# A change to a kernel

A Trainium2 kernel in raw Bass. Each change is traced through the code before it is run; then its result is given, and at the end why.

## The inputs

From the reference program:

~~~python
kernel_name = 'mk_gnn_preln_d1_gnn_r32_a22cc9'
_drawn_inputs = setup_inputs
def setup_inputs(seed: int=0):
    np.random.seed(seed)
    _w = jnp.asarray
    def _rec_inputs():
        import jax
        import jax.numpy as jnp
        _gk = jax.random.key(seed)
        x = -0.000202 + 1 * jax.random.normal(jax.random.fold_in(_gk, 1), (50000, 128), jnp.float32)
        src = jax.random.randint(jax.random.fold_in(_gk, 2), (25000,), 0, 50000, jnp.int32)
        dst = jnp.minimum((50000 * jax.random.uniform(jax.random.fold_in(_gk, 3), (25000,)) ** 2.0).astype(jnp.int32), 49999)
        _o = jnp.argsort(dst, stable=True)
        src = src[_o]
        dst = dst[_o]
        edge_weight = jax.random.uniform(jax.random.fold_in(_gk, 12), (25000,), jnp.float32, 0.0, 0.999998)
        return (x, src, dst, edge_weight)
    x, src, dst, edge_weight = _rec_inputs()
    def _L0_gnn_setup():
        import jax, jax.numpy as jnp
        import numpy as np
        N, E, H = (50000, 25000, 128)
        LN_EPS = 1e-05
        def layer_norm(x, gamma, beta):
            mu = jnp.mean(x, axis=-1, keepdims=True)
            var = jnp.mean((x - mu) ** 2, axis=-1, keepdims=True)
            return (x - mu) * jax.lax.rsqrt(var + LN_EPS) * gamma + beta
        key = jax.random.key(seed)
        ks = jax.random.split(key, 8)
        sc = 1.0 / np.sqrt(2 * H)
        return {'x': jax.random.normal(ks[0], (N, H), dtype=jnp.float32), 'edge_index': jax.random.randint(ks[1], (2, E), 0, N, dtype=jnp.int64), 'edge_weights': jax.random.uniform(ks[2], (E,), dtype=jnp.float32), 'msg_w': jax.random.normal(ks[3], (2 * H, H), dtype=jnp.float32) * sc, 'msg_b': jnp.zeros((H,), jnp.float32), 'msg_g': jnp.ones((H,), jnp.float32), 'msg_beta': jnp.zeros((H,), jnp.float32), 'upd_w': jax.random.normal(ks[4], (2 * H, H), dtype=jnp.float32) * sc, 'upd_b': jnp.zeros((H,), jnp.float32), 'upd_g': jnp.ones((H,), jnp.float32), 'upd_beta': jnp.zeros((H,), jnp.float32), 'gate_w': jax.random.normal(ks[5], (H, 1), dtype=jnp.float32) / np.sqrt(H), 'gate_b': jnp.zeros((1,), jnp.float32)}
    _L0_gnn_all = _L0_gnn_setup()
    _L0_gnn_in = {k: v for k, v in _L0_gnn_all.items() if k in ('msg_w', 'msg_b', 'msg_g', 'msg_beta', 'upd_w', 'upd_b', 'upd_g', 'upd_beta', 'gate_w', 'gate_b')}
    del _L0_gnn_all
    return {'x': x, 'src': src, 'dst': dst, 'edge_weight': edge_weight, 'L0_gnn_msg_w': _L0_gnn_in['msg_w'], 'L0_gnn_msg_b': _L0_gnn_in['msg_b'], 'L0_gnn_msg_g': _L0_gnn_in['msg_g'], 'L0_gnn_msg_beta': _L0_gnn_in['msg_beta'], 'L0_gnn_upd_w': _L0_gnn_in['upd_w'], 'L0_gnn_upd_b': _L0_gnn_in['upd_b'], 'L0_gnn_upd_g': _L0_gnn_in['upd_g'], 'L0_gnn_upd_beta': _L0_gnn_in['upd_beta'], 'L0_gnn_gate_w': _L0_gnn_in['gate_w'], 'L0_gnn_gate_b': _L0_gnn_in['gate_b']}
def setup_inputs(seed=0):
    import zlib
    import numpy as np
    out = dict(_drawn_inputs(seed))
    spreads = {'L0_gnn_msg_b': (0.0, 0.659),
     'L0_gnn_msg_g': (1.0, 0.6),
     'L0_gnn_msg_beta': (0.0, 0.8),
     'L0_gnn_upd_b': (0.0, 0.1),
     'L0_gnn_upd_g': (1.0, 0.2),
     'L0_gnn_upd_beta': (0.0, 0.276)}
    factors = {}
    for name, (base, spread) in spreads.items():
        noise = np.random.default_rng([zlib.crc32(name.encode()), seed]).standard_normal(out[name].shape)
        drawn = base * np.exp(spread * noise) if base else spread * noise
        out[name] = jnp.asarray(drawn.astype(out[name].dtype))
    for name, factor in factors.items():
        out[name] = (out[name] * factor).astype(out[name].dtype)
    return out
~~~

## The kernel

This version passes the check below. Parts that the changes do not touch are left out, as marked.

~~~python
from contextlib import ExitStack
import concourse.bass as bass
from concourse import mybir
N, E, H = 50000, 25000, 128
P = 128
G = 4
NG = -(-N // (P * G))
LAST_BASE = N - P * G
J = 196
EG = J // G
EPAD = P * J
FULL = E // J
REST = E - FULL * J
# ... lines 14 to 30 stand in the diff
class Group:
    def __init__(self, at, turn=None, un=0, bases=None):
        self.at, self.turn, self.un, self.bases = at, turn, un, bases
    def back(self, k):
        return Group(self.at - k, self.turn, self.un, self.bases)
    def times(self, c, d=0):
        return c * self.at + d if self.turn is None else self.turn * (c * self.un) + (c * self.at + d)
    def rounds(self, c, d=0, ring=4):
        a = c * (self.at // ring) + d
        return a if self.turn is None else self.turn * (c * self.un // ring) + a
class Steps:
# ... lines 42 to 45 left out
    def mark(self, ins):
        self.n += 1
        assert self.n <= self.per
# ... lines 49 to 51 left out
    def after(self, eng, g, n=None):
        eng.wait_ge(self.sem, g.times(self.per, self.per if n is None else n))
def run_steps(eng, step, n_groups, skew, lead, un, first=0, beside=None, until=None):
    turns = ((n_groups - 1 if until is None else until) - lead) // un
    stop = lead + turns * un
    for s in range(first, lead):
        step(Group(s))
    with eng.Fori(0, turns) as i:
        bases = {}
        for u in range(un):
            step(Group(lead + u, i, un, bases))
    for s in range(stop, n_groups + skew):
        step(Group(s))
        if beside is not None and s >= n_groups:
            beside(Group(s - n_groups))
def straight_steps(step, n_groups, skew, first, beside=None):
    for s in range(first, n_groups + skew):
# ... lines 69 to 74 stand in the diff
    return g.turn is not None or g.at >= n
def build(nc, x, src, dst, edge_weight, msg_w, msg_b, msg_g, msg_beta, upd_w, upd_b, upd_g, upd_beta,
          gate_w, gate_b, out):
    ctx = ExitStack()
    nc.disable_value_cache = True
    with ctx:
        def sb(name, shape, dt=f32):
            return ctx.enter_context(nc.sbuf_tensor(name, shape, dt))
        def sem(name):
            return ctx.enter_context(nc.semaphore(name))
# ... lines 85 to 97 left out
        acc = sb("acc", [P, 4, G, H])
        at_ = sb("at", [P, 2, G * H])
        xload = sb("xload", [P, XS, G, H])
# ... lines 101 to 104 left out
        be_msg = sb("be_msg", [P, H])
# ... lines 106 to 120 left out
        mv = sb("mv", [P, 4, 16, 2])
# ... lines 122 to 135 left out
        src_i = sb("src_i", [P, J], i32)
        cont_wb = sb("cont_wb", [P, 2 * J])
        dst_i = cont_wb[:, 0:J].bitcast(i32)
        w_f = cont_wb[:, J:2 * J]
        gidx = sb("gidx", [P, J], i32)
        sidx = sb("sidx", [P, J], i32)
# ... lines 142 to 145 left out
        prep = acc[:, :, :, :].rearrange("p a b c -> p (a b c)")
        def pre(i, n=J):
            return prep[:, i * (J + 4):i * (J + 4) + n]
        ones_j, run_f, run_b, is_last, cnt, viol, dst_f, is_first, ok = (pre(i) for i in range(9))
        cont = pre(9, J + 1)
# ... lines 151 to 157 left out
        h_dst = xload
        TAIL_SLOT = EG - RING
# ... lines 160 to 164 left out
        spare = ring[:, EPAD:EPAD + 5 * J + 8].bitcast(i32)
        rank_i = spare[:, 0:J]
        rec = spare[:, J:5 * J]
        stage_r, stage_e = spare[:, 5 * J:5 * J + 1], spare[:, 5 * J + 4:5 * J + 8]
        pt = ctx.enter_context(nc.psum_tensor("pt", [P, 2, G * H], f32))
        pm = ctx.enter_context(nc.psum_tensor("pm", [P, G, H], f32))
        pa = ctx.enter_context(nc.psum_tensor("pa", [P, G * H], f32))
        py = ctx.enter_context(nc.psum_tensor("py", [P, 2, G, 2 * H], f32))
# ... lines 173 to 188 left out
        s_x = [sem(f"x_loaded{i}") for i in range(XS)]
# ... lines 190 to 218 left out
        ed = stages("edge", {**common, "stats": 4, "h": 2, "ht": 1, "flip": 2,
                             "gamma_m": 1,
                             "gate": 2,
                             "rest": 1,
                             "msgw": 1,
                             "sum": G,
# ... lines 225 to 230 left out
        def slot(g, part, n=G):
            a = (g.at % RING) * 2 * G * H + part * G * H
            return rows4(ring[:, a:a + n * H])
        def one_mark(L, eng, g, ins):
            L.begin(eng, g)
            L.mark(ins)
        def row_stats(L, g, rows, at):
            for m in range(rows.shape[1]):
                last = nc.vector.bn_stats(st[:, g.at % 4, at + m, :], rows[:, m, :])
            return last
        def aggregate(L, g, n):
            for m in range(n):
                last = nc.vector.bn_aggr(mv[:, (g.at + 1) % 4, m, :], st[:, g.at % 4, m, :])
# ... lines 244 to 263 left out
        def minus_mean(dve, d, g, n, factor=-1.0):
            d["rstd"].after(dve, g.back(-1))
            s4 = (g.at + 1) % 4
            one_mark(d["nb"], dve, g, nc.vector.scalar_tensor_tensor(
                nb[:, s4, 0:n], mv[:, s4, 0:n, 0], factor, rs[:, s4, 0:n], ALU.mult, ALU.mult))
        def h_rows(g, dest, rows, at):
            s4 = (g.at + 1) % 4
            for m in range(rows.shape[1]):
                last = nc.scalar.activation(dest[:, m, :], rows[:, m, :], ACT.Relu, bias=nb[:, s4, at + m:at + m + 1],
                                            scale=rs[:, s4, at + m:at + m + 1])
            return last
        def squares(prod, slot, at, n=G, j=0, scale=float(H) ** -0.5):
            for k in range(n):
                last = nc.scalar.activation(junk[:, j, k, :], prod[:, k, 0:H], ACT.Square, scale=scale,
                                            accum_out=mv[:, slot, at + k, 1:2])
            return last
        def post(act, d, g, slot, at, n=G, scale=float(H) ** -0.5):
            d["upd"].after(act, g)
            squares(py[:, g.at % 2], slot, at, n, 0, scale)
            one_mark(d["post"], act, g, nc.scalar.activation(ge[:, g.at % 2, 0:n], py[:, g.at % 2, 0:n, H], ACT.Exp,
                                                             scale=-1.0))
        def gates(act, g, which):
            L, b = ed["gate"], g.at % 4
            if which == 0:
                ed["post"].after(act, g)
                L.begin(act, g)
                L.mark(nc.scalar.activation(e1[:, b, :], ge[:, g.at % 2, :], ACT.Ln, bias=1.0))
            else:
                L.wait()
                L.mark(nc.scalar.activation(gt[:, b, :], e1[:, b, :], ACT.Exp, scale=-1.0))
        def gated_relu(act, d, g, n=G, first=0, done=True):
            if first == 0:
                d["beta"].after(act, g)
            for k in range(first, n):
                last = nc.scalar.activation(t_buf[:, g.at % 4, k, :], t_buf[:, g.at % 4, k, :], ACT.Relu,
                                            scale=gt[:, g.at % 4, k:k + 1])
            if done:
                one_mark(d["relu"], act, g, last)
        def gain(dve, d, g, which, n=G):
# ... lines 303 to 313 left out
        def mix_row(g, k, h, xr, dest):
            return nc.vector.scalar_tensor_tensor(dest[:, k, :], h[:, k, :], omg[:, g.at % 4, k:k + 1], xr[:, k, :],
                                                  ALU.mult, ALU.add)
        def over_rows(v, n=G):
            return v[:, :].unsqueeze(1).to_broadcast([P, n, H])
        def by_std(t, prod, slot, at, row, op=ALU.mult, n=G, before_last=None):
            for k in range(n):
                if k == n - 1 and before_last is not None:
                    before_last()
                last = nc.vector.scalar_tensor_tensor(t[:, k, :], prod[:, k, 0:H], rs[:, slot, at + k:at + k + 1],
                                                      row[:, :], ALU.mult, op)
            return last
# ... lines 326 to 334 left out
        def _(sp):
            sp.wait_ge(s_memset, 1)
            def edge_column(dest, a, landed):
                for lo, hi in ((0, WIDE), (WIDE, FULL)):
                    sp.dma_start(dest[lo:hi, :], a[lo * J:hi * J].rearrange("(p j) -> p j", j=J)).then_inc(landed, 16)
# ... lines 340 to 348 left out
            def node_step(s):
                if live(s, NG):
                    if beyond(s, XS):
                        nd["mix"].after(sp, s.back(XS))
                    sp.dma_start(xload[:, s.at % XS], rows(x, s)).then_inc(s_x[s.at % XS], 16)
# ... lines 354 to 360 left out
                if s.turn is not None and s.at in (lead + 1, lead + 5):
                    i = (s.at - lead) // 4
                    sp.wait_ge(s_bounced[i], s.turn * (G * 16) + G * 16)
                    sp.dma_start(staged_dram[bass.ds(s.turn * (2 * P) + i * P, P), :], bounce[i]).then_inc(s_staged[i], 16)
# ... lines 365 to 374 left out
            def edge_step(g):
                ed["sum"].after(sp, g)
                c = g.times(G)
                v = sums_v[:, c:c + G, :] if g.turn is None else sums_v[:, bass.ds(c, G), :]
                sp.dma_start(v, acc[:, g.at % 4]).then_inc(s_sums[g.at % 4], 16)
                i = g.at - 3 - (DIRECT - RING)
                if g.turn is None and 0 <= i < STAGED:
                    q = i + DIRECT
                    ed["mix"].after(sp, Group(q - RING))
# ... lines 384 to 387 left out
                    sp.dma_start(slot(Group(q), 1), staged_dram[i * P:(i + 1) * P, :].rearrange("p (k h) -> p k h", k=G)
                                 ).then_inc(s_reload[i % 4], 16)
            run_steps(sp, edge_step, EG, 0, DIRECT - RING + 3 + STAGED, 4)
            for i in range(4):
                sp.wait_ge(s_st[i], 16 * len(range(i, NG, 4)))
                sp.wait_ge(s_sums[i], 16 * len(range(i, EG, 4)))
                sp.wait_ge(s_scat[i], 16 * G * len(range(i, EG, 4)))
            sp.wait_ge(s_to, 16)
        @block.gpsimd
        def _(pool):
# ... lines 398 to 400 left out
            nc.gpsimd.iota(tidx[:, 2:3], [[0, 1]], base=0, channel_multiplier=J).then_inc(s_const, 1)
            pool.wait_ge(s_const, 1)
            nc.gpsimd.affine_select(out=ident[:, :], in_=ones[:, :], compare_op=ALU.is_equal, fill=0.0, base=0,
# ... lines 404 to 408 left out
            pool.wait_ge(s_prep, FLAG)
            unordered = pool.value_load(flag_i[0:1, 0:1], min_val=0, max_val=1)
            with pool.If(unordered > 0):
# ... lines 412 to 414 left out
                with pool.Fori(0, J) as t:
# ... lines 416 to 424 left out
                pool.dma_start(rec[:, :], sorted_dram.rearrange("(p j) c -> p (j c)", j=J)).then_inc(s_back, 16)
# ... lines 426 to 428 left out
            if_tail = dict(bounds_check=pool.to_reg(N - 1), oob_is_err=False)
            def gather(dest, rows, idx, s):
                pool.indirect_dma_start(out=dest, out_offset=None, in_=rows,
                                        in_offset=bass.IndirectOffsetOnAxis(ap=idx, axis=0),
                                        **(if_tail if rows is x else {})).then_inc(s, 16)
# ... lines 434 to 436 left out
            def gather_src(g, k):
# ... lines 438 to 440 left out
                gather(slot(Group(g), 0)[:, k, :], x, src_i[:, c:c + 1], s_gsrc[g % 4])
            def gather_dst(g, k):
# ... lines 443 to 445 left out
                gather(slot(Group(g), 1)[:, k, :], x, gidx[:, c:c + 1], s_gdst[g % 4])
            pool.wait_ge(s_prep, BORDERS2)
# ... lines 448 to 451 left out
            pool.wait_ge(s_prep, TARGETS)
# ... lines 453 to 455 left out
            for g in range(NG):
                if 30 <= g < 30 + 4 * STAGED:
# ... lines 458 to 461 left out
                    gather(bounce[i % 2][:, k * H:(k + 1) * H], x, gidx[:, c:c + 1], s_bounced[i % 2])
# ... lines 463 to 467 left out
                nd["mix"].after(pool, Group(g))
            assert done == len(prefetch) and bounced == STAGED * G
            for g in range(AHEAD):
                ed["h"].after(pool, Group(g), 1)
                for k in range(G):
                    gather_src(g + RING, k)
            refills = [(part, g, k) for g in range(RING, EG)
                       for part in (((gather_src,) if g >= RING + AHEAD else ()) + ((gather_dst,) if g < DIRECT else ()))
# ... lines 476 to 478 left out
            pool.wait_ge(s_prep, INDICES)
            refilled = 0
            for g in range(EG):
                if g == EG - 2:
                    for i in range(4):
# ... lines 484 to 490 stand in the diff
                upto = min(len(refills), (g + 1) * len(refills) // REFILLED + 1)
                for part, q, k in refills[refilled:upto]:
                    if k == 0 and part is gather_src:
                        ed["h"].after(pool, Group(q - RING), 1)
                    elif k == 0:
                        ed["mix"].after(pool, Group(q - RING))
                    assert q - RING <= g + (AHEAD if part is gather_src else 0)
# ... lines 498 to 505 left out
        def _(dve):
            prep_n = [0]
            def link(ins):
                prep_n[0] += 1
                ins.then_inc(s_prep, 1)
                dve.wait_ge(s_prep, prep_n[0])
# ... lines 512 to 514 left out
            nc.vector.memset(cont[:, :], 0.0)
            nc.vector.memset(mv[:, :, :, :], 1.0)
            link(nc.vector.memset(ones_j, 1.0))
            dve.wait_ge(s_dst, 3 * 16)
            dve.wait_ge(s_const, 2)
            def node_rows(s):
                g = s.back(4)
                fin, new = live(g, NG), live(s, NG)
                if fin:
                    gain(dve, nd, g, 0)
                if new:
                    dve.wait_ge(s_x[s.at % XS], s.rounds(16, 16, XS))
                    L = nd["stats"]
                    row_stats(L, s, xload[:, s.at % XS, 0:1], 0)
                if fin:
                    gain(dve, nd, g, 1)
                if new:
                    row_stats(L, s, xload[:, s.at % XS, 1:2], 1)
                if fin:
                    gain(dve, nd, g, 2)
                if live(s.back(1), NG):
                    minus_mean(dve, nd, s.back(1), G)
                if new:
                    L.begin(dve, s)
                    L.mark(row_stats(L, s, xload[:, s.at % XS, 2:4], 2))
                if fin:
                    if beyond(g, 4):
                        dve.wait_ge(s_st[g.at % 4], g.rounds(16))
                    nd["rstd"].after(dve, s)
                    one_mark(nd["gamma"], dve, g, by_std(t_buf[:, g.at % 4], py[:, g.at % 2], s.at % 4, G, g_upd, ALU.mult, G,
                                                         L.wait if new else None))
                elif new:
# ... lines 547 to 549 left out
                if fin:
                    nd["gain"].after(dve, g)
                    for k in range(G):
                        last = mix_row(g, k, hrow[:, g.at % 4], xload[:, g.at % XS], o[:, g.at % 4])
                    one_mark(nd["mix"], dve, g, last)
# ... lines 555 to 562 left out
            def border_columns():
                link(nc.vector.tensor_copy(dst_f, dst_i[:, :]))
                nc.vector.tensor_scalar(dbf, ones[:, :], dst_f[:, 0:1], None, ALU.mult)
                link(nc.vector.tensor_scalar(dbl, ones[:, :], dst_f[:, J - 1:J], None, ALU.mult))
            border_columns()
            assert prep_n[0] == BORDERS1, prep_n
            nc.vector.tensor_tensor(viol[:, 0:J - 1], dst_f[:, 0:J - 1], dst_f[:, 1:J], ALU.is_gt)
            link(nc.vector.memset(viol[:, J - 1:J], 0.0))
            link(nc.vector.reduce_sum(col[:, 0:1], viol, AX.X))
            dve.wait_ge(s_prep_pe, 1)
            link(nc.vector.scalar_tensor_tensor(scr, pm[:, 0, :], dst_f[:, J - 1:J], below[:, :],
                                                ALU.is_lt, ALU.mult, accum_out=col[:, 1:2]))
            link(nc.vector.tensor_tensor(col[:, 2:3], col[:, 0:1], col[:, 1:2], ALU.add))
            assert prep_n[0] == VIOLATIONS, prep_n
            dve.wait_ge(s_prep_pe, 2)
            link(nc.vector.tensor_scalar(flag_i[0:1, 0:1], pm[0:1, 2, 0:1], 1.0, None, ALU.min))
            assert prep_n[0] == FLAG, prep_n
            unordered = dve.value_load(flag_i[0:1, 0:1], min_val=0, max_val=1)
            with dve.If(unordered > 0):
                fall = [0]
                def flink(ins, n=None):
                    fall[0] += 1
                    ins.then_inc(s_fall, 1)
                    dve.wait_ge(s_fall, fall[0] if n is None else n)
                nc.vector.memset(keys[:, E:EPAD], float(NO_NODE))
# ... lines 588 to 590 left out
                key_cols = keys[:, :].rearrange("p (q j) -> p q j", j=J)
                half = EPAD // 2
                with dve.Fori(0, J) as t:
                    d = dst_f[:, bass.ds(t, 1)]
                    for m in range(2):
                        nc.vector.tensor_scalar(smaller[:, m * half:(m + 1) * half], keys[:, m * half:(m + 1) * half], d, None,
                                                ALU.is_lt, ALU.add, accum_out=col[:, 4 + m:5 + m])
                    nc.vector.scalar_tensor_tensor(scr, key_cols[:, :, bass.ds(t, 1)].rearrange("p q a -> p (q a)"), d,
                                                   above[:, :], ALU.is_equal, ALU.mult,
# ... lines 600 to 603 left out
                    nc.vector.tensor_tensor(col[:, 7:8], col[:, 4:5], col[:, 5:6], ALU.add).then_inc(s_fall, 1)
                    dve.wait_ge(s_fall, t * 3 + 3)
                    nc.vector.tensor_tensor(rank_i[:, bass.ds(t, 1)], col[:, 7:8], col[:, 6:7],
                                            ALU.add).then_inc(s_fall, 1)
# ... lines 608 to 613 left out
                dve.wait_ge(s_back, 16)
                nc.vector.tensor_copy(src_i[:, :], rec_v[:, :, 0])
                nc.vector.tensor_copy(dst_i[:, :], rec_v[:, :, 1])
                nc.vector.tensor_copy(w_f[:, :], rec_v[:, :, 2].bitcast(f32)).then_inc(s_rank, 1)
                dve.wait_ge(s_rank, 2)
# ... lines 619 to 624 stand in the diff
            nc.vector.scalar_tensor_tensor(size_col[:, :], size_col[:, :], -1.0, size_col[:, :], ALU.mult, ALU.max)
            link(nc.vector.reduce_sum(wmean[:, :], w_all[:, :, :], AX.X))
            nc.vector.tensor_scalar(size_col[:, :], size_col[:, :], TINY, None, ALU.max)
            nc.vector.tensor_scalar(sign[:, :], sign[:, :], -1.0, None, ALU.add)
            nc.vector.tensor_scalar(bias_sum[0:1, :], bias_sum[0:1, :], 1.0 / H, None, ALU.mult)
            link(nc.vector.tensor_scalar(wmean[:, :], wmean[:, :], 1.0 / H, None, ALU.mult))
            nc.vector.scalar_tensor_tensor(bias[0:1, 0, 0:H], bias[0:1, 0, 0:H], bias_sum[0:1, 0:1], sign[0:1, :],
                                           ALU.subtract, ALU.mult)
            link(nc.vector.tensor_scalar(bias[0:1, 0, H:2 * H], bias[0:1, 0, H:2 * H], bias_sum[0:1, 1:2], None,
                                         ALU.subtract))
            nc.vector.tensor_scalar(w_u1[:, 0:H], w_all[:, 2, :], wmean[:, 2:3], None, ALU.subtract)
            link(nc.vector.tensor_copy(bias_b[0:1, 0, :], bias[0:1, 0, :]))
            link(nc.vector.tensor_tensor(bias[0:1, 1, :], bias[0:1, 0, :], bias_b[0:1, 0, :], ALU.subtract))
            link(nc.vector.tensor_copy(bias_b[0:1, 1, :], bias[0:1, 1, :]))
            link(nc.vector.tensor_tensor(bias[0:1, 2, :], bias[0:1, 1, :], bias_b[0:1, 1, :], ALU.subtract))
# ... lines 640 to 653 stand in the diff
            node_step(Group(2))
            nc.vector.tensor_copy(col[:, 9:10], run_f[:, J - 1:J])
            link(nc.vector.reduce_sum(col[:, 10:11], is_first, AX.X))
            dve.wait_ge(s_prep_pe, 3)
            nc.vector.scalar_tensor_tensor(carry_m[:, :], pm[:, 0, :], dst_f[:, J - 1:J], below[:, :],
                                           ALU.is_equal, ALU.mult)
            link(nc.vector.scalar_tensor_tensor(m2, pm[:, 1, :], dst_f[:, 0:1], above[:, :],
                                                ALU.is_equal, ALU.mult))
            assert prep_n[0] == MATRICES, prep_n
            link(nc.vector.tensor_tensor(cnt, run_f, run_b, ALU.add))
            node_step(Group(3))
            dve.wait_ge(s_prep_pe, 4)
            link(nc.vector.tensor_copy(col[:, 12:14], pm[:, 2, 0:2]))
# ... lines 667 to 669 left out
                                               ALU.subtract, ALU.mult)
            link(nc.vector.tensor_scalar(w_all[:, 3, :], w_all[:, 3, :], wmean[:, 3:4], size_col[:, :],
                                         ALU.subtract, ALU.mult))
            link(nc.vector.tensor_scalar(sizes, sizes, TINY, None, ALU.max))
            link(nc.vector.reciprocal(sizes, sizes))
# ... lines 675 to 701 stand in the diff
                    ed["rstd"].after(dve, s)
                    one_mark(ed["gamma"], dve, g, by_std(t_buf[:, g.at % 4], py[:, g.at % 2], s.at % 4, 3 * G, g_upd))
                    beta(dve, ed, g, t_buf[:, g.at % 4], be_upd)
                if new:
                    L.begin(dve, s)
# ... lines 707 to 710 left out
                    L.mark(row_stats(L, s, slot(s, 1), G))
                if live(q, EG):
                    weights = cont_wb[:, q.at * 2 * G + G:(q.at + 1) * 2 * G]
                    ed["gamma_m"].after(dve, q)
                    one_mark(ed["msgw"], dve, q, nc.vector.scalar_tensor_tensor(
                        acc[:, q.at % 4], acc[:, q.at % 4], 0.0, weights.unsqueeze(2).to_broadcast([P, G, H]),
                        ALU.max, ALU.mult))
                if node is not None:
                    node_sum(node)
                if fin:
                    ed["rest"].after(dve, g)
                    if beyond(g, 4):
                        dve.wait_ge(s_scat[g.at % 4], g.rounds(16 * G))
# ... lines 724 to 747 stand in the diff
                if s.turn is None and s.at == 0:
                    link(nc.vector.scalar_tensor_tensor(cnt, is_first, col[:, 12:13], cnt, ALU.mult, ALU.add))
                    nc.vector.tensor_scalar(col[:, 14:15], col[:, 12:13], 0.0, None, ALU.is_gt)
                    nc.vector.tensor_scalar(col[:, 15:16], col[:, 13:14], 0.0, None, ALU.is_gt)
                    link(nc.vector.scalar_tensor_tensor(cnt, is_last, col[:, 13:14], cnt, ALU.mult, ALU.add))
                    nc.vector.tensor_scalar(col[:, 16:17], col[:, 10:11], float(J), None, ALU.is_equal)
                    link(nc.vector.tensor_scalar(cnt, cnt, -1.0, None, ALU.add))
                elif s.turn is None and s.at == 1:
                    link(nc.vector.reciprocal(cnt, cnt))
                    nc.vector.tensor_scalar(ok[:, 0:J - 1], cont[:, 1:J], -1.0, 1.0, ALU.mult, ALU.add)
                    nc.vector.tensor_scalar(ok[:, J - 1:J], col[:, 15:16], -1.0, 1.0, ALU.mult, ALU.add)
                    nc.vector.tensor_tensor(col[:, 17:18], col[:, 16:17], col[:, 15:16], ALU.mult)
                    nc.vector.tensor_scalar(is_first, is_first, col[:, 14:15], None, ALU.mult)
                    link(nc.vector.tensor_tensor(cnt, cnt, w_f[:, :], ALU.mult))
                elif s.turn is None and s.at == 2:
                    cw_v = cont_wb[:, :].rearrange("p (g a k) -> p g a k", a=2, k=G)
                    nc.vector.tensor_copy(cw_v[:, :, 0, :], cont[:, 0:J].rearrange("p (g k) -> p g k", k=G))
# ... lines 765 to 777 stand in the diff
                    nc.vector.tensor_copy(tidx[:, 0:1], dst_f[:, 0:1])
                    link(nc.vector.scalar_tensor_tensor(tidx[:, 2:3], col[:, 10:11], -1.0, tidx[:, 2:3], ALU.add, ALU.add))
                    assert prep_n[0] == INDICES, prep_n
            run_steps(dve, node_step, NG, 0, 9, 8, first=4)
            for s in range(6):
                edge_step(Group(s), Group(NG + s))
            z = Group(0)
            tx, th = tail_x.unsqueeze(1), tail_h.unsqueeze(1)
            def tail_step(s):
                L = tl["stats"]
# ... lines 788 to 791 left out
                elif s.at == 2:
                    L.wait()
                    L.mark(nc.vector.bn_aggr(tail_mv[:, 0, :], tail_st[:, :]))
                elif s.at == 4:
                    tl["rstd"].after(dve, z)
                    one_mark(tl["nb"], dve, z, nc.vector.scalar_tensor_tensor(
                        tail_nb[:, :], tail_mv[:, 0, 0:1], -1.0, tail_rs[:, 0:1], ALU.mult, ALU.mult))
            straight_steps(edge_step, EG, 8, 6, tail_step)
            tl["msg"].after(dve, z)
            dve.wait_ge(s_tf, 16)
            one_mark(tl["sum"], dve, z, nc.vector.tensor_tensor(tail_a, pm[:, 0, :], tail_f, ALU.add))
# ... lines 803 to 805 left out
            one_mark(tl["mix"], dve, z, mix_row(z, 0, th, tx, tail_o.unsqueeze(1)))
            ed["final"].after(dve, Group(EG - 1))
            dve.wait_ge(tl["rstd"].sem, 2)
            one_mark(tl["gamma"], dve, z, nc.vector.scalar_tensor_tensor(
# ... lines 810 to 813 left out
        def _(act):
# ... lines 815 to 820 left out
            for dest, a in ((g_msg, msg_g), (be_msg, msg_beta), (g_upd, upd_g), (be_upd, upd_beta)):
# ... lines 822 to 824 left out
            act.wait_ge(s_prep, BORDERS1)
            def evacuate(d, g, dest, source, func, stage, flip):
                d[flip].after(act, g)
                one_mark(d[stage], act, g, nc.scalar.activation(dest, source, func))
            def node_step(s):
                r = s.back(6)
                if live(r, NG):
                    gated_relu(act, nd, r, 1, done=False)
                if live(s.back(1), NG):
                    nd["stats"].after(act, s.back(1))
                if live(s.back(4), NG):
                    nd["post"].after(act, s.back(4))
# ... lines 837 to 841 left out
                if live(g, NG):
                    evacuate(nd, g, ht_dst[:, g.at % 4, :], pt[:, g.at % 2, :], ACT.Copy, "ht", "flip")
                if not filling:
                    rstds(act, nd, s, 2 * G)
                if live(r, NG):
                    gated_relu(act, nd, r, first=1)
                node_h(s)
                node_post(s)
            def node_h(s):
                g = s.back(1)
                if live(g, NG):
                    nd["nb"].after(act, g)
                    one_mark(nd["h"], act, g, h_rows(g, hrow[:, g.at % 4], xload[:, g.at % XS], 0))
            def node_post(s):
# ... lines 856 to 867 stand in the diff
                    if live(node.back(1), NG):
                        nd["stats"].after(act, node.back(1))
# ... lines 870 to 876 stand in the diff
                        for b in range(2):
                            act.wait_ge(s_staged[b], 16 * STAGED // 2)
                    nc.scalar.activation(ht_src[:, g.at % 2, :], pt[:, 0, :], ACT.Copy)
                    ed["flip"].after(act, g)
                    one_mark(ed["ht"], act, g, nc.scalar.activation(ht_dst[:, (g.at + NG) % 4, :], pt[:, 1, :], ACT.Copy))
                if node is not None:
                    n = node.back(2)
                    if live(n, NG):
# ... lines 885 to 896 stand in the diff
                    H_.begin(act, g)
# ... lines 898 to 917 stand in the diff
            z = Group(0)
            def tail_std(n):
                nc.scalar.activation(tail_ln[:, n:n + 1], tail_mv[:, n, 1:2], ACT.Ln, bias=eps_col[:, :]
                                     ).then_inc(tl["ln"].sem, 1)
                act.wait_ge(tl["ln"].sem, n + 1)
                nc.scalar.activation(tail_rs[:, n:n + 1], tail_ln[:, n:n + 1], ACT.Exp, scale=-0.5
                                     ).then_inc(tl["rstd"].sem, 1)
            def tail_step(s):
                if s.at == 3:
                    tl["stats"].after(act, z)
                    tail_std(0)
                elif s.at == 5:
                    tl["nb"].after(act, z)
                    one_mark(tl["h"], act, z, nc.scalar.activation(tail_h, tail_x, ACT.Relu, bias=tail_nb[:, :],
                                                                   scale=tail_rs[:, 0:1]))
            straight_steps(edge_step, EG, 7, 6, tail_step)
            evacuate(tl, z, ht_dst[:, 0, 0:H], pt[:, 0, 0:H], ACT.Copy, "ht", "flip")
            evacuate(tl, z, at_[:, 1, 0:H], pa[:, 0:H], ACT.Copy, "at", "aflip")
            tl["upd"].after(act, z)
            nc.scalar.activation(junk[:, 0, 0, :], py[:, 0, 0, 0:H], ACT.Square, scale=float(H) ** -0.5,
                                 accum_out=tail_mv[:, 1, 1:2])
            one_mark(tl["post"], act, z, nc.scalar.activation(ge[:, 0, 0:1], py[:, 0, 0:1, H], ACT.Exp, scale=-1.0))
            tl["post"].after(act, z)
            tail_std(1)
            gated_relu(act, tl, z, 1)
        @block.tensor
        def _(pe):
            def flip(dest, rows):
                for k in range(rows.shape[1]):
                    last = nc.tensor.transpose(dest[:, k * H:(k + 1) * H], rows[:, k, :], ident[:, :])
                return last
# ... lines 949 to 955 left out
            pe.wait_ge(s_prep, BORDERS1)
            spread(pm[:, 0, :], dbf).then_inc(s_prep_pe, 1)
            pe.wait_ge(s_prep, VIOLATIONS)
            nc.tensor.matmul(pm[0:1, 2, 0:1], col[:, 2:3], ones[:, 0:1], start=True, stop=True).then_inc(s_prep_pe, 1)
            pe.wait_ge(s_prep, BORDERS2)
            spread(pm[:, 0, :], dbf)
            spread(pm[:, 1, :], dbl).then_inc(s_prep_pe, 1)
            def node_step(s):
                g = s.back(1)
                if live(g, NG):
                    nd["h"].after(pe, g)
                    one_mark(nd["flip"], pe, g, flip(pt[:, g.at % 2, :], hrow[:, g.at % 4]))
                g = s.back(2)
                if live(g, NG):
# ... lines 970 to 972 left out
                    for k in range(0, G, 2):
                        put_bias(py[:, g.at % 2, k:k + 2, 0:H + 1], H, 2 * H + 1)
                    for k in range(G):
                        last = nc.tensor.matmul(py[:, g.at % 2, k, 0:H + 1], ht_dst[:, g.at % 4, k * H:(k + 1) * H],
# ... lines 977 to 987 stand in the diff
                        ed["gamma_m"].after(pe, g.back(1))
                    if g.turn is None and g.at == 0:
                        pe.wait_ge(s_prep, MESSAGE_W)
                    put_bias(pm[:, :, :], 0, H)
                    for k in range(G):
                        nc.tensor.matmul(pm[:, k, :], ht_src[:, g.at % 2, k * H:(k + 1) * H], w_all[:, 0, :],
                                         start=False, stop=False)
# ... lines 995 to 1005 stand in the diff
                    else:
                        nd["gamma"].after(pe, Group(NG - 1))
                    ed["at"].after(pe, g)
                    for k in range(0, G, 2):
                        put_bias(py[:, g.at % 2, k:k + 2, 0:H + 1], H, 2 * H + 1)
                    for k in range(G):
                        nc.tensor.matmul(py[:, g.at % 2, k, 0:H], at_[:, g.at % 2, k * H:(k + 1) * H], w_all[:, 3, :],
                                         start=False, stop=False)
# ... lines 1014 to 1020 stand in the diff
                    ed["flip"].n = 1
                    ed["flip"].mark(flip(pt[:, 1, :], h_dst[:, (g.at + NG) % XS]))
            node_step(Group(0))
            node_step(Group(1))
            pe.wait_ge(s_prep, MATRICES)
            nc.tensor.matmul(pm[:, 2, 0:1], carry_m[:, :], col[:, 9:10], start=True, stop=True)
            nc.tensor.matmul(pm[:, 2, 1:2], m2, col[:, 10:11], start=True, stop=True).then_inc(s_prep_pe, 1)
            pe.wait_ge(s_b3, 16)
            pe.wait_ge(s_prep, WEIGHTS)
            run_steps(pe, node_step, NG, 2, 9, 8, first=2, beside=edge_step)
            straight_steps(edge_step, EG, 5, 2)
            z = Group(0)
            nc.tensor.matmul(pm[:, 0, :], carry_m[:, :], acc[:, (EG - 1) % 4, G - 1, :], start=True, stop=True
                             ).then_inc(tl["msg"].sem, 1)
            tl["h"].after(pe, z)
            nc.tensor.transpose(pt[:, 0, 0:H], tail_h, ident[:, :]).then_inc(tl["flip"].sem, 1)
# ... lines 1037 to 1046 left out
def kernel(**inputs):
# ... lines 1048 to 1056 left out
    out = nc.dram_tensor("out", (N, H), f32, kind="ExternalOutput").ap()
# ... lines 1058 to 1060 left out
~~~

## The check

Each version is built for the chip and then run in the instruction-level simulator with its race detector on. The run must end, and the outputs must be finite and agree with the reference within bounds. A version can fail by a data race, a semaphore race, a deadlock, NaN or inf, wrong values, a read of memory that it has not written, or a refusal by the build. The simulator fills memory that was never written with NaN and refuses most reads of bytes that still belong to an earlier tile.

## Change 1, to the kernel above

~~~diff
--- before.py
+++ after.py
@@ -14,17 +14,18 @@
 WIDE = 112
 RING = 32
 EARLY = 5
-AHEAD = 7
+AHEAD = 6
 REFILLED = 36
 STAGED = 14
 DIRECT = EG - STAGED
+HELD = EG - 3
 EPS = 1e-5
 FAR = float(1 << 20)
 TINY = 1e-30
 NO_NODE = 1 << 17
 EUN = 8
 XS = 8
-BORDERS1, VIOLATIONS, FLAG, WEIGHTS, BORDERS2, TARGETS, MATRICES, MESSAGE_W, INDICES = 3, 7, 8, 15, 17, 18, 21, 27, 37
+BORDERS1, VIOLATIONS, FLAG, BORDERS2, TARGETS, WEIGHTS, MATRICES, MESSAGE_W, INDICES = 3, 7, 8, 10, 11, 18, 21, 27, 38
 f32, bf16, i32 = mybir.dt.float32, mybir.dt.bfloat16, mybir.dt.int32
 u32, u8 = mybir.dt.uint32, mybir.dt.uint8
 ALU, ACT, AX = mybir.AluOpType, mybir.ActivationFunctionType, mybir.AxisListType
@@ -69,6 +70,11 @@
         step(Group(s))
         if beside is not None and s >= n_groups:
             beside(Group(s - n_groups))
+def edge_back(s, k):
+    g = s.at - k
+    if s.at < EG or g < HELD:
+        return s.back(k)
+    return Group(g - 1 if s.at > EG and g > HELD else -1)
 def live(g, n_groups):
     return g.turn is not None or 0 <= g.at < n_groups
 def beyond(g, n):
@@ -484,7 +490,7 @@
                         pool.wait_ge(s_sums[i], 16 * len(range(i, EG, 4)))
                     gather(tail_f, sums_dram, tidx[:, 2:3], s_tf)
                 pool.wait_ge(ed["final"].sem, g + 1)
-                ed["flip"].after(pool, Group(min(g + 6, EG - 1)))
+                ed["flip"].after(pool, Group(min(g + 5, EG - 1)))
                 for k in range(G):
                     c = g * G + k
                     scatter(o[:, g % 4, k, :], sidx[:, c:c + 1], s_scat[g % 4])
@@ -619,6 +625,12 @@
             with dve.Else():
                 nc.vector.memset(col[:, 8:9], 0.0)
             node_step(Group(0))
+            border_columns()
+            assert prep_n[0] == BORDERS2, prep_n
+            nc.vector.tensor_scalar(gidx[:, :], dst_f, float(N - 1), None, ALU.min)
+            link(nc.vector.tensor_tensor(cont[:, 1:J], dst_f[:, 1:J], dst_f[:, 0:J - 1], ALU.is_equal))
+            assert prep_n[0] == TARGETS, prep_n
+            nc.vector.tensor_tensor_scan(run_f, cont[:, 0:J], ones_j, 0.0, ALU.mult, ALU.add)
             dve.wait_ge(s_w, 11 * 16)
             nc.vector.tensor_scalar(sign[:, :], g_msg[:, :], 0.0, 2.0, ALU.is_ge, ALU.mult)
             nc.vector.reduce_sum(bias_sum[0:1, 0:2], bias[0:1, 0, 0:2 * H].rearrange("p (a h) -> p a h", a=2), AX.X)
@@ -640,14 +652,8 @@
             nc.vector.tensor_copy(bias_b[0:1, 2, :], bias[0:1, 2, :]).then_inc(s_bsplit, 1)
             dve.wait_ge(s_bsplit, 1)
             assert prep_n[0] == WEIGHTS, prep_n
-            border_columns()
-            assert prep_n[0] == BORDERS2, prep_n
             dve.wait_ge(s_e, 6 * 16)
             node_step(Group(1))
-            nc.vector.tensor_scalar(gidx[:, :], dst_f, float(N - 1), None, ALU.min)
-            link(nc.vector.tensor_tensor(cont[:, 1:J], dst_f[:, 1:J], dst_f[:, 0:J - 1], ALU.is_equal))
-            assert prep_n[0] == TARGETS, prep_n
-            nc.vector.tensor_tensor_scan(run_f, cont[:, 0:J], ones_j, 0.0, ALU.mult, ALU.add)
             nc.vector.tensor_tensor_scan(run_b[:, ::-1], cont[:, 1:J + 1][:, ::-1], ones_j, 0.0, ALU.mult, ALU.add)
             nc.vector.tensor_scalar(is_first, dst_f, dst_f[:, 0:1], None, ALU.is_equal)
             link(nc.vector.tensor_scalar(is_last, dst_f, dst_f[:, J - 1:J], None, ALU.is_equal))
@@ -675,27 +681,28 @@
             link(nc.vector.tensor_tensor(be_msg[:, :], be_msg[:, :], sizes, ALU.mult))
             assert prep_n[0] == MESSAGE_W, prep_n
             def edge_step(s, node=None):
-                g, m = s.back(7), s.back(4)
+                g, m = edge_back(s, 6), edge_back(s, 3)
                 fin, new, summing = live(g, EG), live(s, EG), live(m, EG)
                 if fin:
                     ed["gate"].after(dve, g)
                     one_mark(ed["rest"], dve, g, nc.vector.tensor_scalar(omg[:, g.at % 4, :], gt[:, g.at % 4, :], -1.0, 1.0,
                                                                          ALU.mult, ALU.add))
-                f = s.back(8)
+                f = edge_back(s, 7)
                 if live(f, EG):
                     final(dve, nc.vector, ed, f, o[:, f.at % 4])
                 if new:
                     dve.wait_ge(s_gsrc[s.at % 4], s.rounds(G * 16, G * 16))
                     L = ed["stats"]
                     row_stats(L, s, slot(s, 0), 0)
-                if live(s.back(1), EG):
-                    minus_mean(dve, ed, s.back(1), 2 * G, -0.5)
-                q = s.back(3)
+                if live(edge_back(s, 1), EG):
+                    minus_mean(dve, ed, edge_back(s, 1), 2 * G, -0.5)
+                q = edge_back(s, 3)
                 if live(q, EG):
                     if beyond(q, 4):
                         dve.wait_ge(s_sums[q.at % 4], q.rounds(16))
-                    ed["rstd"].after(dve, s)
-                    one_mark(ed["gamma_m"], dve, q, by_std(acc[:, q.at % 4], pm, s.at % 4, 2 * G, be_msg, ALU.add))
+                    scaled = s.back(1) if q.at == HELD else s
+                    ed["rstd"].after(dve, scaled)
+                    one_mark(ed["gamma_m"], dve, q, by_std(acc[:, q.at % 4], pm, scaled.at % 4, 2 * G, be_msg, ALU.add))
                 if node is not None:
                     node_rows(node)
                 if fin:
@@ -724,24 +731,25 @@
                     else:
                         dve.wait_ge(s_st[g.at], 16 * len(range(g.at, NG, 4)))
                 if summing:
-                    ed["msgw"].after(dve, m)
                     before = acc[:, (m.at - 1) % 4, G - 1, :]
                     S = ed["sum"]
                     S.begin(dve, m)
                 for k in range(G):
+                    if fin:
+                        last = mix_row(g, k, h_dst[:, (g.at + NG) % XS], slot(g, 1), o[:, g.at % 4])
+                        if k == G - 1:
+                            one_mark(ed["mix"], dve, g, last)
                     if summing:
                         if k:
                             S.wait()
+                        else:
+                            ed["msgw"].after(dve, m)
                         S.mark(nc.vector.scalar_tensor_tensor(acc[:, m.at % 4, k, :], before, cont_wb[:, m.at * 2 * G + k:m.at * 2 * G + k + 1],
                                                               acc[:, m.at % 4, k, :], ALU.mult, ALU.add))
                         before = acc[:, m.at % 4, k, :]
-                    if fin:
-                        last = mix_row(g, k, h_dst[:, (g.at + NG) % XS], slot(g, 1), o[:, g.at % 4])
                     if new and k in (0, 2):
                         L.wait()
                         moment(L, s, 2 * G, k // 2)
-                if fin:
-                    one_mark(ed["mix"], dve, g, last)
                 if new:
                     L.wait()
                     moment(L, s, 2 * G, 2)
@@ -765,13 +773,12 @@
                     nc.vector.tensor_copy(cw_v[:, :, 1, :], cnt.rearrange("p (g k) -> p g k", k=G))
                     nc.vector.tensor_scalar(col[:, 18:19], col[:, 17:18], -1.0, 1.0, ALU.mult, ALU.add)
                     link(nc.vector.tensor_scalar(is_first, is_first, -1.0, 1.0, ALU.mult, ALU.add))
+                    link(nc.vector.memset(acc[:, 3, G - 1, :], 0.0))
                 elif s.turn is None and s.at == 3:
-                    nc.vector.memset(acc[:, 3, G - 1, :], 0.0)
                     nc.vector.tensor_tensor(col[:, 19:20], col[:, 18:19], col[:, 14:15], ALU.mult)
                     link(nc.vector.tensor_tensor(ok, ok, is_first, ALU.mult))
                     nc.vector.tensor_scalar(col[:, 20:21], col[:, 19:20], -FAR, FAR, ALU.mult, ALU.add)
                     link(nc.vector.scalar_tensor_tensor(ok, dst_f, float(N), ok, ALU.is_lt, ALU.mult))
-                elif s.turn is None and s.at == 4:
                     link(nc.vector.tensor_scalar(ok, ok, -FAR, FAR, ALU.mult, ALU.add))
                     nc.vector.tensor_tensor(sidx[:, :], dst_f, ok, ALU.add)
                     nc.vector.tensor_tensor(tidx[:, 1:2], dst_f[:, 0:1], col[:, 20:21], ALU.add)
@@ -856,12 +863,12 @@
                 if live(s.back(3), NG):
                     post(act, nd, s.back(3), (s.at + 1) % 4, G)
             def edge_step(s, node=None):
-                if live(s.back(1), EG):
-                    ed["stats"].after(act, s.back(1))
-                if live(s.back(7), EG):
-                    ed["post"].after(act, s.back(7))
-                if live(s.back(3), EG):
-                    ed["square_m"].after(act, s.back(3))
+                if live(edge_back(s, 1), EG):
+                    ed["stats"].after(act, edge_back(s, 1))
+                if live(edge_back(s, 6), EG):
+                    ed["post"].after(act, edge_back(s, 6))
+                if live(edge_back(s, 3), EG):
+                    ed["square_m"].after(act, edge_back(s, 3))
                 logs(act, ed, s, 4 * G, 1.0 / H)
                 rstds(act, ed, s, 4 * G)
                 if node is not None and live(node.back(4), NG):
@@ -870,7 +877,7 @@
                     nd["post"].after(act, node.back(4))
                     logs(act, nd, node, 2 * G)
                     rstds(act, nd, node, 2 * G)
-                g = s.back(2)
+                g = edge_back(s, 2)
                 if live(g, EG):
                     ed["flip"].after(act, g, 1)
                     if g.turn is None and g.at == 0:
@@ -885,12 +892,12 @@
                         evacuate(nd, n, ht_dst[:, n.at % 4, :], pt[:, n.at % 2, :], ACT.Copy, "ht", "flip")
                     if live(node.back(6), NG):
                         gated_relu(act, nd, node.back(6))
-                g = s.back(5)
+                g = edge_back(s, 4)
                 if live(g, EG):
                     evacuate(ed, g, at_[:, g.at % 2, :], pa[:, :], ACT.Copy, "at", "aflip")
-                if live(s.back(6), EG):
-                    post(act, ed, s.back(6), (s.at + 1) % 4, 3 * G, G, 1.0)
-                g = s.back(1)
+                if live(edge_back(s, 5), EG):
+                    post(act, ed, edge_back(s, 5), (s.at + 1) % 4, 3 * G, G, 1.0)
+                g = edge_back(s, 1)
                 if live(g, EG):
                     ed["nb"].after(act, g)
                     H_ = ed["h"]
@@ -898,20 +905,20 @@
                     H_.mark(h_rows(g, hrow[:, (g.at + NG) % 4], slot(g, 0), 0))
                 if node is not None:
                     node_h(node)
-                if live(s.back(6), EG):
-                    gates(act, s.back(6), 0)
+                if live(edge_back(s, 5), EG):
+                    gates(act, edge_back(s, 5), 0)
                 if live(g, EG):
                     H_.mark(h_rows(g, h_dst[:, (g.at + NG) % XS], slot(g, 1), G))
                 if node is not None:
                     node_post(node)
-                if live(s.back(6), EG):
-                    gates(act, s.back(6), 1)
-                if live(s.back(7), EG):
-                    ed["gate"].after(act, s.back(7))
-                    gated_relu(act, ed, s.back(7))
-                if live(s.back(2), EG):
-                    ed["msg"].after(act, s.back(2))
-                    one_mark(ed["square_m"], act, s.back(2), squares(pm, (s.at + 1) % 4, 2 * G, G, 1, 1.0))
+                if live(edge_back(s, 5), EG):
+                    gates(act, edge_back(s, 5), 1)
+                if live(edge_back(s, 6), EG):
+                    ed["gate"].after(act, edge_back(s, 6))
+                    gated_relu(act, ed, edge_back(s, 6))
+                if live(edge_back(s, 2), EG):
+                    ed["msg"].after(act, edge_back(s, 2))
+                    one_mark(ed["square_m"], act, edge_back(s, 2), squares(pm, (s.at + 1) % 4, 2 * G, G, 1, 1.0))
             run_steps(act, node_step, NG, 0, 9, 8)
             for s in range(6):
                 edge_step(Group(s), Group(NG + s))
@@ -977,11 +984,11 @@
                                                 w_u1[:, :], start=False, stop=k % 2 == 1)
                     one_mark(nd["upd"], pe, g, last)
             def edge_step(s):
-                g = s.back(5)
+                g = edge_back(s, 4)
                 if live(g, EG):
                     ed["sum"].after(pe, g)
                     one_mark(ed["aflip"], pe, g, flip(pa[:, :], acc[:, g.at % 4]))
-                g = s.back(2)
+                g = edge_back(s, 2)
                 if live(g, EG):
                     ed["ht"].after(pe, g)
                     if beyond(g, 1):
@@ -995,11 +1002,11 @@
                         last = nc.tensor.matmul(pm[:, k, :], ht_dst[:, (g.at + NG) % 4, k * H:(k + 1) * H], w_all[:, 1, :],
                                                 start=False, stop=k == G - 1)
                     one_mark(ed["msg"], pe, g, last)
-                g = s.back(1)
+                g = edge_back(s, 1)
                 if live(g, EG):
                     ed["h"].after(pe, g, 1)
                     one_mark(ed["flip"], pe, g, flip(pt[:, 0, :], hrow[:, (g.at + NG) % 4]))
-                g = s.back(5)
+                g = edge_back(s, 4)
                 if live(g, EG):
                     if beyond(g, 2):
                         ed["gamma"].after(pe, g.back(2))
@@ -1014,7 +1021,7 @@
                         last = nc.tensor.matmul(py[:, g.at % 2, k, 0:H + 1], ht_dst[:, (g.at + NG) % 4, k * H:(k + 1) * H],
                                                 w_u1[:, :], start=False, stop=k % 2 == 1)
                     one_mark(ed["upd"], pe, g, last)
-                g = s.back(1)
+                g = edge_back(s, 1)
                 if live(g, EG):
                     ed["h"].after(pe, g)
                     ed["flip"].begin(pe, g)
~~~

### Trace

1. Hunks in order.
 - Constants: `AHEAD` 7→6, `HELD = 46` (EG = 49), `s_prep` thresholds renumbered.
 - New `edge_back(s, k)`, which picks the group for an edge stage.
 - Pool: scatter waits for `flip` of g+5 instead of g+6.
 - DVE prologue: `border_columns`, `gidx`, `cont`, the `run_f` scan move ahead of the weight preparation (`dst_f`, `dbf`, `dbl`, `pm`).
 - DVE `edge_step`: stage distances 7/4/8 become 6/3/7, `scaled` added, `mix` before each sum, `msgw` wait at k == 0 (`acc`, `o`, `rs`, `mv`).
 - Index preparation: memset of `acc[:, 3, G-1]` moves to step 2, step 4's work to step 3.
 - ACT: waits, `at`, `post`, `gates`, `relu`, `msg` squares use `edge_back`.
 - PE: `aflip`, `msg`, `flip`, `upd` use `edge_back`.

2. `s_prep` counts. `ones_j` 1, borders 3, violations 7, flag 8. Then borders 10, `cont` 11, seven weight links 18, `is_last` 19, `col[:, 10:11]` 20, `m2` 21. The step from 21 to 27 is unchanged. Edge step 0 adds three (30), step 1 two (32), step 2 now two (34), step 3 four (38). These equal 10, 11, 18, 21, 27, 38, so the asserts hold.

3. Does early `border_columns` disturb `pm`? PE overwrites `pm[:, 0, :]` after BORDERS2 = 10. DVE's reads of the first `spread` and of `pm[0:1, 2, 0:1]` are links 6 and 8, each waited through. `dst_f` comes from `dst_i`, covered by `dve.wait_ge(s_dst, 3 * 16)`. TARGETS now precedes DVE's `s_e` wait; whether the pool waits for `s_e` itself lies in omitted lines 448 to 451. BORDERS2 already preceded that wait in the old order. No fault is shown.

4. Does the earlier memset hit live preparation data? `acc[:, 3, 3, :]` is floats 1920 to 2047 of a partition; `cont` = `pre(9, J + 1)` is 1800 to 1996, so they overlap. The last read of `cont` is the step-2 copy into `cw_v`, which precedes the linked `is_first` instruction; the memset follows that wait. The first sum, m = 0 at step 3, reads the zeros after the memset's link. At step 3 `gamma_m` writes only floats 0 to 511, while `dst_f`, `is_first`, `ok` start at 1200, 1400 and 1600; `acc[:, 1]` is written at step 4, after the moved index work. This closes.

5. Refills with AHEAD = 6: dst for groups 32 to 34 gives 12, src for 38 to 48 gives 44, total 56 (the ordering lines 476 to 478 are left out). In listed order the second dst group starts at g = 2, the third at g = 5, and every src group satisfies q − 32 ≤ g + 6. The assert holds. The new `flip` wait for g+5 is met at PE step g+6, before `final(g)` at DVE step g+7, and in the tail `flip(48)` at step 50 pairs with `final(43)` at step 50. Mix of 44 at step 50 needs the scatter of 40, which needs `final(40)`, from DVE step 47, and of the flips only `flip(45)`. No cycle.

6. `edge_back` by hand. For s = 48 it is plain `back`. At s = 49: k = 1, 2, 3 give g = 48, 47, 46, all ≥ HELD, and `s.at > EG` is false, so each is `Group(-1)`, dead; k = 4 gives 45. At s = 50: k = 1, 2, 3 give 48, 47, 46; k = 4 is dead; k = 5 gives 45. Step 49 is a bubble for groups 46 to 48. Ends: k = 4 reaches 48 at s = 53 (PE skew 5), k = 6 at s = 55 (ACT skew 7), k = 7 at s = 56 (DVE skew 8). Trip counts suffice.

7. Does the delayed `gamma_m` read the right `rs` slot? ACT squares of group 46 run at s = 48 into `mv` slot (48+1)%4 = 1. ACT's rstds of step 49 normalise slot 1. DVE's `gamma_m` of 46 runs at s = 50 with `scaled = s.back(1)`, slot 49%4 = 1. Group 47: squares at 50 into slot 3, `gamma_m` at 51, slot 3. `minus_mean(48)` at s = 50 waits `d["rstd"].after(dve, g.back(-1))`, that is step 49, and uses slot 1. So the rstd of step 49 must consume both the stats of group 48 and the squares of group 46.

8. What makes ACT's step 49 wait for those inputs? Ahead of `logs(act, ed, s, 4 * G, 1.0 / H)` stand three waits.
 - `if live(edge_back(s, 1), EG): ed["stats"].after(...)`: at s = 49 this is `Group(-1)`, so no wait. The old line waited for `stats` of group 48.
 - `edge_back(s, 6)` = 43: the wait on `post` stands.
 - `if live(edge_back(s, 3), EG): ed["square_m"].after(...)`: again `Group(-1)`; the old line waited for group 46.
 Yet `logs` and `rstds` are called unconditionally for s = 49. The skipped waits run at s = 50, after the reads they should guard.

9. Can another wait order DVE's stats(48) before ACT's logs(49)? DVE finishes stats(48) at the end of step 48: `moment(L, s, 2 * G, 2)` after the sum loop. ACT's step-48 waits on DVE work are `stats(47)`, from DVE step 47, `nb(47)`, marked early in DVE step 48, and `beta(42)` through `gated_relu`, before the sum loop. Its `msg(46)` depends on PE, which waited `gamma_m(45)`, also before the loop. `at` of 44 depends on `sum(44)`, from DVE step 47. `post` of 43 comes from ACT and PE. None implies the last `moment`. The bodies of `moment`, `logs`, `rstds` are in omitted lines 244 to 263; but every printed caller places the `stats` wait before `logs` (`nd["stats"].after(act, node.back(1))` before `logs(act, nd, node, 2 * G)`), which points to no wait inside.

10. The same hole holds for the squares: ACT writes `mv[:, 1, 2G.., 1:2]` as `accum_out` at the end of step 48 and reads it in logs(49) with no wait on `square_m(46)`. The Trainium skill's VectorE page reports that a ScalarE accumulator output used as the next operation's `scale` without a semaphore was read stale, so queue order does not cover it.

11. Remaining places. `mix` is marked before the last sum; its own operands are unchanged and its mark rides on its last row. The `msgw` wait still precedes the first sum. PE's `upd(g)` waits `gamma(g-2)`, at DVE step s, the same relative distance as before. `ht_dst` slot reuse is a longer gap than the read distance. These close.

12. Ranking. The surest fault is at edge step 49: the activation engine's logs read `mv` slot 1 while DVE's statistics of group 48 and ACT's own squares of group 46 are unordered with it. The race detector should report this first; stale statistics would otherwise give wrong values in late groups. The residual doubt is a wait hidden in `logs`. The forecast is a data race.

Verdict before the run: it fails with a data race (chance of passing: 14 in 100).

### Result

The version failed with a data race.

~~~text
RaceCondition: Single-core race (core 0)
READ(mv) without proper synchronization with prior op WRITE(mv) which is DVE instruction #3807, but this READ is only synchronized with DVE instructions through #3789.
Prior Instruction I-5342 : DVE TensorScalarPtr wait:S[edge_stats]>=195 out=[dt.float32@mv_set+33:[[128, 128], [2, 8]]] in=[dt.float32@s_dif_set:[[8, 128], [1, 8]], 32, dt.float32@s_var_set:[[8, 128], [1, 8]]] op0=AluOpType.mult reverse0=False op1=AluOpType.add reverse1=False apply_transpose=False is_tensor_scalar_addr=False is_scalar_tensor_tensor=True is_tensor_tensor_scan=False negate_second_output=False  update:S[edge_stats]++1
Current Instruction I-8131 : ACT Activation wait:S[edge_post]>=44 out=[dt.float32@lnv_set+16:[[64, 128], [1, 16]]] in=[dt.float32@mv_set+33:[[128, 128], [2, 16]], dt.float32@eps_col_set:[[1, 128], [1, 1]], 0.0078125, 0] func=ActivationFunctionType.Ln  update:S[edge_ln]++1
~~~

## Trying a fix

Steps 8 and 9 found this: I-5342, waiting for `edge_stats` 195, makes the 196th and last mark of group 48. I-8131 is the log of edge step 49 on `mv` slot 1, carrying only `edge_post` 44. The same lines must restore `square_m` 46, step 10's hole.

~~~diff
--- before.py
+++ after.py
@@ -864,10 +864,11 @@
                     post(act, nd, s.back(3), (s.at + 1) % 4, G)
             def edge_step(s, node=None):
-                if live(edge_back(s, 1), EG):
-                    ed["stats"].after(act, edge_back(s, 1))
+                if live(s.back(1), EG):
+                    ed["stats"].after(act, s.back(1))
                 if live(edge_back(s, 6), EG):
                     ed["post"].after(act, edge_back(s, 6))
-                if live(edge_back(s, 3), EG):
-                    ed["square_m"].after(act, edge_back(s, 3))
+                squared = s.back(3) if s.at == EG else edge_back(s, 3)
+                if live(squared, EG):
+                    ed["square_m"].after(act, squared)
                 logs(act, ed, s, 4 * G, 1.0 / H)
                 rstds(act, ed, s, 4 * G)
~~~

At step 49 the logs now follow `stats` of 48, finished in DVE step 48, and `square_m` of 46, finished in ACT step 48. Neither producer needs ACT step 49, so no cycle appears. Steps 50 to 52 wait for squares 46, 47 and 48, all issued earlier; a plain `s.back(3)` at step 50 would have waited for its own later squares. Left-out lines and a race hidden behind this one remain the risk. Chance of passing: 84 in 100.

The patched version passed the check.

The run confirms that the `mv` race is gone and nothing hidden behind it fails; the patched version was not run on a chip. It cures the fault: both waits again precede the logs of step 49. At step 50 the `stats` wait is absent, but group 48 is already covered. Apart from the `stats` guard, and the `square_m` guard at step 49, which go back to `s.back(1)` and `s.back(3)`, no part of the change is given up. The `square_m` hunk was not tested alone, so its need is not proven by a run.

## Why change 1 failed

The deciding rule is the Trainium skill's architecture page: engines run in parallel and synchronise only through semaphores. Before the change, `s.back(1)` and `s.back(3)` at edge step 49 gave groups 48 and 46, so both waits stood ahead of the unconditional `logs`. A chip could thus read stale variances too (not run).

The trace in hindsight. The forecast was right. Step 8 decided it, and it holds. Step 9 leaned on the left-out bodies of `moment`, `logs` and `rstds`; the message settles that doubt, since the activation carries only the `edge_post` wait and is ordered with DVE only through #3789. Step 10 named a second fault, which the message does not mention. It was not run alone, and the patched version closes it with the `squared` wait. Steps 3 and 5 left open the omitted `s_e` wait and refill order; the patched version keeps both and passes.

To carry over. When a pipeline gains a bubble step through a remapped group index, run each guarded wait at that step and check whether the consumer after it still executes. Where it does, that wait, an earlier one or another ordering must still cover every producer whose data the consumer reads, whatever index the remap gives at that step.
